# A change to a kernel

A Trainium2 kernel in raw Bass. Each change is traced through the code before it is run; then its result is given, and at the end why.

## The inputs

From the reference program:

~~~python
kernel_name = 'mk_perceiver_d2_seqx_r4_79e72f'
~~~

The reference program's inputs, by name, type and shape:

~~~text
x: float32 [1, 128, 512]
ctx_2048: float32 [1, 12544, 512]
mask_BxSx4224_bf0: bool [1, 128, 1056]
L0_xattn_W_fc: float32 [512, 512]
L0_xattn_b_fc: float32 [512]
L0_xattn_W_q: float32 [512, 512]
L0_xattn_b_q: float32 [512]
L0_xattn_W_k: float32 [512, 512]
L0_xattn_b_k: float32 [512]
L0_xattn_W_v: float32 [512, 512, 1, 1]
L0_xattn_b_v: float32 [512]
L0_attn_log_decay: float32 [16]
L0_attn_Wq: float32 [512, 512]
L0_attn_Wk: float32 [512, 512]
L0_attn_Wv: float32 [512, 512]
L0_attn_Wo: float32 [512, 512]
L0_attn_Wg1: float32 [512, 32]
L0_attn_Wg2: float32 [32, 512]
L0_attn_norm_w: float32 [512]
L0_ffn_gate_w: float32 [16, 512]
L0_ffn_w_gate: float32 [16, 512, 352]
L0_ffn_w_up: float32 [16, 512, 352]
L0_ffn_w_down: float32 [16, 352, 512]
L0_ffn_sw_gate: float32 [512, 704]
L0_ffn_sw_up: float32 [512, 704]
L0_ffn_sw_down: float32 [704, 512]
L1_xattn_wq: float32 [512, 512]
L1_xattn_wk: float32 [512, 512]
L1_xattn_wv: float32 [512, 512]
L1_xattn_wo: float32 [512, 512]
L1_attn_W_in: float32 [1024, 512]
L1_attn_W_out: float32 [512, 1024]
L1_attn_A_theta: float32 [2, 512, 16]
L1_attn_B_real: float32 [2, 512, 16]
L1_attn_B_imag: float32 [2, 512, 16]
L1_attn_C_real: float32 [2, 512, 16]
L1_attn_C_imag: float32 [2, 512, 16]
L1_attn_norm_w: float32 [512]
L1_ffn_w_up: float32 [1024, 512]
L1_ffn_w_down: float32 [512, 1024]
~~~

## The kernel

This version passes the check below. Parts that the changes do not touch are left out, as marked.

~~~python
from contextlib import ExitStack
import concourse.bass as bass
from concourse import mybir
ALU = mybir.AluOpType
ACT = mybir.ActivationFunctionType
AX = mybir.AxisListType
F32 = mybir.dt.float32
F32R = mybir.dt.float32r
BF16 = mybir.dt.bfloat16
P = 128
D = 512
KC = D // P
H = 16
DH = D // H
HG = 4
NG = H // HG
CT = 512
EPS = 1e-5
E = 16
TOPK = 4
I = 352
NE = E + 2
# ... lines 23 to 25 left out
I2 = 1024
MAGIC = 12582912.0
I32 = mybir.dt.int32
# ... lines 29 to 31 left out
def perceiver_kernel(nc, x_in, ctx_in, ctxT_in, WfcT_in, WqT_in, WkT_in, WvT_in, bcol_in, rows_in,
# ... lines 33 to 35 left out
    NTOK = ctx_in.shape[0]
    FULL = NTOK // CT
    TAIL = NTOK - FULL * CT
    NCH = FULL + 1
    assert TAIL % P == 0 and 0 < TAIL < CT and FULL % 2 == 0
    ctx = ExitStack()
    with ctx:
        def sb(name, shape, dt=F32):
            return ctx.enter_context(nc.sbuf_tensor(name, shape, dt))
        sems = {}
        def S(name):
            if name not in sems:
                sems[name] = ctx.enter_context(nc.semaphore(name))
            return sems[name]
        SC = [ctx.enter_context(nc.psum_tensor(f"scores{j}", [P, 512], F32)) for j in range(4)]
        TB = ctx.enter_context(nc.psum_tensor("turned", [P, 512], F32))
        PVB = ctx.enter_context(nc.psum_tensor("weighted", [P, 512], F32))
        GB = [ctx.enter_context(nc.psum_tensor(f"gemm{j}", [P, 512], F32)) for j in range(2)]
        BANKS = [*SC, TB, PVB, *GB]
        Wfc = [sb(f"wfc_{p}", [P, KC, D], F32R) for p in ("hi", "lo")]
        Wk = [sb(f"wk_{p}", [P, KC, D], F32R) for p in ("hi", "lo")]
        Wv = [sb(f"wv_{p}", [P, KC, D], F32R) for p in ("hi", "lo")]
        cx = [sb(f"ctx_{p}", [P, KC, CT], F32R) for p in ("hi", "lo")]
        sup = [sb(f"sup_{p}", [P, KC, CT], F32R) for p in ("hi", "lo")]
        kk = [sb(f"k_{p}", [P, NG, CT], F32R) for p in ("hi", "lo")]
# ... lines 61 to 64 left out
        def ar(at, *dims):
            n = 1
            for d in dims:
                n *= d
            assert at + n <= AR
            v = arena[:, at:at + n]
            if len(dims) == 2:
                v = v.rearrange("p (a b) -> p a b", a=dims[0])
            if len(dims) == 3:
                v = v.rearrange("p (a b c) -> p a b c", a=dims[0], b=dims[1])
            return v
# ... lines 76 to 83 left out
        ra = ar(12800, D)
        rb = ar(12288, D)
        w32 = {"k": ar(4096, KC, D), "v": ar(6144, KC, D), "fc": ar(8192, KC, D), "q": ar(10240, KC, D)}
        A_w = {"q": ar(0, KC, D), "k": ar(2048, KC, D), "v": ar(6144, KC, D), "o": ar(8704, KC, D)}
        A_g2 = arena[0:DH, 8192:8704]
        A_q, A_k, A_v, A_s = ar(10752, NG, P), ar(11264, NG, P), ar(11776, D), ar(12288, D)
        A_row = ar(12800, D)
        EW = 2 * KC * I + 3 * D
        e_gate = [ar(EW * i, KC, I) for i in range(3)]
        e_up = [ar(EW * i + KC * I, KC, I) for i in range(3)]
# ... lines 94 to 106 stand in the diff
        S_row, S_t = ar(14336, D), ar(13824, D)
# ... lines 108 to 114 stand in the diff
        xT = sb("xT", [P, KC, P])
        bcol = sb("bcol", [P, 3, KC])
        ldb = sb("log_decay", [P, H])
# ... lines 118 to 122 left out
        nb = [sb(f"nbias{i}", [P, H]) for i in range(2)]
# ... lines 124 to 129 left out
        diff = sb("distance", [P, P])
        low = sb("lower", [P, 16, 16])
        wt = sb("route", [P, NE])
        pr = sb("route_probs", [P, E])
        c1 = sb("cols", [P, H])
# ... lines 135 to 152 left out
        def ge(eng, sem, value):
            if isinstance(value, int) and value <= 0:
                return
            eng.wait_ge(sem, value)
# ... lines 157 to 169 left out
        def _(sp):
            def load(dst, src, name):
                sp.dma_start(dst, src).then_inc(S(name), 16)
            def load_w(dst, src, name):
                load(dst, src.rearrange("(c p) n -> p c n", p=P), name)
# ... lines 175 to 187 stand in the diff
            for r, part in enumerate((kk[0], kk[1], kk[0])):
# ... lines 189 to 225 left out
            sp.wait_ge(S("ctx_lo_ready"), NCH)
            load_w(A_w["q"], A_Wq, "a_wq")
            sp.wait_ge(S("sup_lo_ready"), KC * NCH)
            load_w(A_w["k"], A_Wk, "a_wk")
            sp.wait_ge(S("pv_done"), NG * FULL)
# ... lines 231 to 239 stand in the diff
                sp.dma_start(e_gate[i], one(eg_in).rearrange("(c p) n -> p c n", p=P)).then_inc(name, 16)
# ... lines 241 to 244 left out
            sp.wait_ge(S("a_projected"), 2)
# ... lines 246 to 252 stand in the diff
                    sp.wait_ge(S("down_done"), i * 3 + k + 1)
# ... lines 254 to 316 stand in the diff
                    .then_inc(S("ctx_lo_ready"), 1)
            def body(s, n_proj, n_att, n_prev, odd=None, n_next=CT):
                c = s + 1
                if n_proj:
                    for f in range(KC):
                        pool.wait_ge(S("sup_hi_ready"), KC * c + f + 1)
# ... lines 323 to 330 stand in the diff
            pool.wait_ge(S("decays_ready"), H)
            dv = decayT.rearrange("p j g c -> p (j g) c")
            pool.affine_select(out=dv, in_=dv, compare_op=ALU.is_ge, fill=0.0, base=0,
                               pattern=[[0, H], [1, P]], channel_multiplier=-1).then_inc(S("decays_masked"), 1)
# ... lines 335 to 337 left out
                body(i * 2 + 2, CT, CT, CT, 0)
# ... lines 339 to 344 stand in the diff
                    pool.dma_start(dbg[n], xa[:]).then_inc(S("dbg"), 16)
# ... lines 346 to 367 stand in the diff
                        .then_inc(S("decays_ready"), 1)
            def evacuate(c, u, n):
                act.wait_ge(S("gemm_done"), NU * c + u + 1)
                bank = GB[u % 2]
                if u < 4:
                    ge(act, S("sup_lo_ready"), KC * (c - 1) + u + 1)
                    act.activation(sup32[:, u, 0:n], bank[:, 0:n], ACT.Relu,
                                   bias=bcol[:, 0, u:u + 1]).then_inc(S("unit_evacuated"), 1)
                elif u < 8:
# ... lines 377 to 381 left out
                    act.activation(kk[0][:, g, 0:n], bank[:, 0:n], ACT.Identity,
                                   bias=bcol[:, 2, g:g + 1]).then_inc(S("unit_evacuated"), 1)
                else:
                    t = u - 8
# ... lines 386 to 392 stand in the diff
                par = s % 2 if isinstance(s, int) else odd
                parity["c"] = 1 - par
                c = s + 1
                for g in range(NG):
                    first = isinstance(c, int) and c == 0
# ... lines 398 to 455 left out
            expert_turned(15, 0)
# ... lines 457 to 475 stand in the diff
        @block.tensor
        def _(pe):
# ... lines 478 to 481 left out
            pe.wait_ge(S("ident_ready"), 1)
# ... lines 483 to 500 left out
            def projection(c, u, n, order=None):
# ... lines 502 to 506 left out
                if u < 4:
# ... lines 508 to 512 left out
                    mms = [(bank[:, 0:n], Wfc[a][:, d, cols], cx[b][:, d, 0:n])
                           for d in range(KC) for a, b in ((0, 0), (0, 1), (1, 0))]
                elif u < 8:
                    cols = slice((u - 4) * P, (u - 3) * P)
# ... lines 517 to 530 stand in the diff
# ... lines 531 to 617 left out
            def product(bank, lhs, rhs, n=D):
                for c in range(KC):
                    last = pe.matmul(bank[:, 0:n], lhs[:, c, :], rhs[:, c, :], start=(c == 0), stop=(c == KC - 1))
                return last
            def product_T(bank, w, x):
                for m in range(KC):
                    for c in range(KC):
                        last = pe.matmul(bank[:, m * P:(m + 1) * P], w[:, c, m * P:(m + 1) * P], x[:, c, :],
                                         start=(c == 0), stop=(c == KC - 1))
                return last
# ... lines 628 to 631 left out
            product_T(SC[0], A_w["q"], xT[:]).then_inc(S("a_projected"), 1)
            pe.wait_ge(S("a_wk"), 16)
            product_T(SC[1], A_w["k"], xT[:]).then_inc(S("a_projected"), 1)
            pe.wait_ge(S("a_wv"), 16)
            product(SC[2], xT[:], A_w["v"]).then_inc(S("a_projected"), 1)
            pe.wait_ge(S("small_weights"), 32)
            for c in range(KC):
                last = pe.matmul(SC[3][0:DH, 0:P], A_g1[:, c, :], xT[:, c, :], start=(c == 0), stop=(c == KC - 1))
            last.then_inc(S("a_g1_done"), 1)
# ... lines 641 to 647 stand in the diff
                    rows = slice(DH * j, DH * j + DH)
                    last = pe.matmul(AB[j][:, g * P:(g + 1) * P], A_k[rows, g, :], A_q[rows, g, :],
# ... lines 650 to 656 stand in the diff
            last.then_inc(S("a_o_done"), 1)
# ... lines 658 to 664 stand in the diff
            pe.wait_ge(S("xT_ready"), 3)
            product(SC[3], xT[:], E_g[:], E).then_inc(S("logits_done"), 1)
            UB = [SC[3], PVB, GB[0]]
            def gate_up(e, k, n):
# ... lines 669 to 673 left out
                product(UB[k], xT[:], e_up[k], I).then_inc(S("gate_up_done"), 1)
# ... lines 675 to 703 left out
# ... lines 704 to 756 stand in the diff
            pe.wait_ge(S("c_wo"), 16)
            product(SC[2], xT[:], C_w["o"]).then_inc(S("c_out_done"), 1)
# ... lines 759 to 768 left out
            pe.wait_ge(S("s_wout"), 16)
# ... lines 770 to 772 left out
            def total(n):
# ... lines 774 to 798 stand in the diff
            last.then_inc(S("ffn_done"), 1)
        @block.vector
        def _(dve):
# ... lines 802 to 816 left out
            def layernorm(dst, src, name):
                link(dve.bn_stats(stat[:], src))
                link(dve.bn_aggr(mv[:], stat[:]))
# ... lines 820 to 827 stand in the diff
                    dve.wait_ge(S("dbg"), 16 * i)
            dve.memset(nb1[1][:], 1e30)
# ... lines 830 to 833 left out
# ... lines 834 to 845 stand in the diff
            dve.tensor_copy(xT[:], TB[:].rearrange("p (c n) -> p c n", c=KC)).then_inc(S("refT_ready"), 1)
            def ctx_hi(c, n):
                dve.wait_ge(S("ctx_loaded"), 16 * (c + 1))
                ge(dve, S("gemm_done"), NU * (c - 1) + 4)
# ... lines 850 to 856 stand in the diff
                dve.wait_ge(S("q_hi_ready"), NG)
                for m in range(NG):
                    dve.scalar_tensor_tensor(out=kk[1][:, m, 0:P], in0=SC[1][:, m * P:(m + 1) * P],
                                             scalar=bcol[:, 1, m:m + 1], in1=kk[0][:, m, 0:P],
                                             op0=ALU.add, op1=ALU.subtract).then_inc(S("q_lo_ready"), 1)
            def unit(c, u, n):
                if u < 4:
                    dve.wait_ge(S("unit_evacuated"), NU * c + u + 1)
                    dve.tensor_copy(sup[0][:, u, 0:n], sup32[:, u, 0:n]).then_inc(S("sup_hi_ready"), 1)
                elif u < 8:
                    g = u - 4
                    dve.wait_ge(S("unit_evacuated"), NU * c + u + 1)
                    dve.scalar_tensor_tensor(out=kk[1][:, g, 0:n], in0=GB[u % 2][:, 0:n],
                                             scalar=bcol[:, 2, g:g + 1], in1=kk[0][:, g, 0:n],
                                             op0=ALU.add, op1=ALU.subtract).then_inc(S("k_lo_ready"), 1)
# ... lines 872 to 937 left out
            def norm_and_turn(i, bank):
                layernorm(xn[:], xa[:], "xn_ready")
                dve.wait_ge(S("xn_turned"), i + 1)
                dve.tensor_copy(xT[:], bank[:].rearrange("p (c n) -> p c n", c=KC)).then_inc(S("xT_ready"), 1)
            def flat(v):
                return v.rearrange("p a b -> p (a b)")
            norm_and_turn(1, TB)
            def silu(dst, bank, n):
                dve.wait_ge(S("a_tanh"), n)
# ... lines 947 to 954 stand in the diff
                dj = flat(decayT[:, j, :, :])
# ... lines 956 to 961 left out
            link(dve.reduce_sum(c1[:], A_s.rearrange("p (h i) -> p h i", h=H), AX.X))
            link(dve.tensor_scalar(c1[:], c1[:], 1.0 / DH, EPS, ALU.mult, ALU.add))
# ... lines 964 to 976 stand in the diff
            link(dve.reduce_max(c1[:, 0:1], SC[3][:, 0:E], AX.X))
            dve.tensor_scalar(c1[:, 0:1], c1[:, 0:1], -1.0, None, ALU.mult).then_inc(S("route_nmax_ready"), 1)
# ... lines 979 to 997 left out
            def hidden(e, k):
                dve.wait_ge(S("mid_tanh"), e + 1)
                dve.tensor_scalar(mid[k], mid[k], 0.5, 0.5, ALU.mult, ALU.add).then_inc(S("mid_sigmoid"), 1)
# ... lines 1001 to 1009 left out
            dve.wait_ge(S("down_done"), NE)
# ... lines 1011 to 1024 stand in the diff
                dve.wait_ge(S("c_max_done"), c + 1)
                dve.scalar_tensor_tensor(out=nb1[odd][:], in0=q1[:], scalar=-SCALE1, in1=nb1[1 - odd][:],
                                         op0=ALU.mult, op1=ALU.min).then_inc(S("c_nbias_low"), 1)
# ... lines 1028 to 1036 stand in the diff
                dve.wait_ge(S("c_pv_done"), c + 1)
# ... lines 1038 to 1064 stand in the diff
            dve.wait_ge(S("s_xi_done"), 1)
# ... lines 1066 to 1070 left out
            link(dve.tensor_tensor(xa[:], xa[:], xn[:], ALU.add))
# ... lines 1072 to 1078 stand in the diff
            snapshot(5)
# ... lines 1080 to 1094 left out
            def quantize(n, name):
                y = had[1][:, 0:n]
                link(dve.tensor_reduce(q1[:], y, AX.X, ALU.max, apply_absolute_value=True))
                link(dve.tensor_scalar(q1[:], q1[:], 1e-5, None, ALU.max))
                link(dve.reciprocal(c1[:, 0:1], q1[:]))
                link(dve.tensor_scalar(c1[:, 0:1], c1[:, 0:1], 127.0, None, ALU.mult))
                link(dve.tensor_scalar(y, y, c1[:, 0:1], MAGIC, ALU.mult, ALU.add))
                link(dve.tensor_scalar(y, y, -MAGIC, 127.0, ALU.add, ALU.min))
                dve.tensor_scalar(y, y, -127.0, None, ALU.max).then_inc(S(name), 1)
            def ternary(w, parts, i, name):
                w2 = flat(w)
                link(dve.reciprocal(wri[:, i:i + 1], wsc[:, i:i + 1]))
                link(dve.tensor_scalar(w2, w2, wri[:, i:i + 1], MAGIC, ALU.mult, ALU.add))
                link(dve.tensor_scalar(w2, w2, -MAGIC, 1.0, ALU.add, ALU.min))
                for p, (dst, src) in enumerate(parts):
                    last = dve.tensor_scalar(dst, src, -1.0, None, ALU.max)
                last.then_inc(S(name), 1)
            def mean_abs(w, i, name):
# ... lines 1113 to 1116 left out
                link(dve.tensor_scalar(wsc[:, i:i + 1], SC[3][:, i:i + 1], 1.0 / (D * I2), 1e-5, ALU.mult, ALU.max))
# ... lines 1118 to 1129 stand in the diff
            for half in range(2):
                last = dve.tensor_scalar(had[1][:, half * D:(half + 1) * D], GB[half][:], c2[:, 0:1], 0.0,
                                         ALU.mult, ALU.max)
# ... lines 1133 to 1150 stand in the diff
    g = lambda name: np.ascontiguousarray(np.asarray(a[name]))
# ... lines 1152 to 1154 left out
    Wv = np.asarray(a["L0_xattn_W_v"]).reshape(D, D)
# ... lines 1156 to 1177 left out
def kernel(**inputs):
# ... lines 1179 to 1183 left out
    for name, a in _layout(inputs):
        arrays[f"in_{name}"] = a
        args.append(nc.dram_tensor(f"in_{name}", a.shape, _mybir.dt.from_np(a.dtype), kind="ExternalInput").ap())
# ... lines 1187 to 1190 left out
~~~

## The check

Each version is built for the chip and then run in the instruction-level simulator with its race detector on. The run must end, and the outputs must be finite and agree with the reference within bounds. A version can fail by a data race, a semaphore race, a deadlock, NaN or inf, wrong values, a read of memory that it has not written, or a refusal by the build. The simulator fills memory that was never written with NaN and refuses most reads of bytes that still belong to an earlier tile. The race detector takes semaphore waits and drains, with what follows from them, as order. Queue order serves between TensorE's matmuls and transposes, except in the row-tile case below; on another engine it does not order a compute instruction's write after an earlier compute instruction's read, whatever the distance. It also counts as data races, when nothing orders them, two engines on one PSUM bank and 32-partition quadrant, reads included; two matmuls from different row tiles of one tiling mode into one bank and quadrant; and two Pool instructions in which different Q7 cores both read or both write the same 16 partitions, the cores being counted from each operand's start partition. A wait on an engine's compute instruction covers its earlier compute instructions. Most reads of SBUF or PSUM bytes last written under another tensor's name are refused, padding included.

## Change 1, to the kernel above

~~~diff
--- before.py
+++ after.py
@@ -94,13 +94,14 @@
         e_down = [ar(EW * i + 2 * KC * I, 3, D) for i in range(3)]
         mid = [ar(3 * EW + I * i, I) for i in range(3)]
         midT = [ar(3 * EW + 3 * I + 3 * P * i, 3, P) for i in range(3)]
-        C_w = {"q": ar(0, KC, D), "k": ar(2048, KC, D), "v": ar(4352, KC, D), "o": ar(6400, KC, D)}
-        C_ctx = [ar(0, KC, D), ar(2048, KC, D)]
-        C_ctxT = [ar(8704, KC, CT), ar(10752, KC, CT)]
-        C_v, C_k = ar(4352, D), ar(4864, KC, P)
+        C_w = {"q": ar(0, KC, D), "k": ar(8704, KC, D), "v": ar(10752, KC, D), "o": ar(8704, KC, D)}
+        C_ctx = [ar(6400, KC, D), ar(0, KC, D)]
+        C_ctxT = [ar(2048, KC, CT), ar(4352, KC, CT)]
         C_p = [ar(12800, CT), ar(13312, CT)]
-        C_pT = [ar(13824, CT), ar(14336, CT)]
-        C_q = ar(14848, KC, P)
+        C_v, C_q, C_k = ar(13824, D), ar(14336, KC, P), ar(14848, KC, P)
+        C_Tparts, C_parts = [cx, Wfc], [sup, Wk]
+        C_pparts = [[kk[x][:, i, :] for x in range(2)] for i in range(2)]
+        C_qparts = [Wv[x][:, :, 0:P] for x in range(2)]
         S_b, S_c = ar(5376, 2, NC8, DS), ar(5632, 2, NC8, DS)
         S_in, S_out = ar(8704, KC, I2), ar(0, NC8, D)
         S_y = ar(12800, NC8, P)
@@ -108,7 +109,6 @@
         U32, D32 = ar(4096, KC, I2), ar(8704, NC8, D)
         had = [ar(12800, I2), ar(13824, I2)]
         ident = sb("ident", [P, P])
-        identb = sb("identb", [P, P], BF16)
         ones = sb("ones", [P, P])
         xa = sb("xa", [P, D])
         xn = sb("xn", [P, D])
@@ -175,13 +175,13 @@
             load(xa[:], x_in, "x_loaded")
             load_w(w32["fc"], WfcT_in, "wfc_loaded")
             load_w(ctx32, ctxT_in[:, 0:CT], "ctx_loaded")
-            load(ra, rows_in[0, :].partition_broadcast(P), "bfc_row_loaded")
-            load(bcol[:], bcol_in, "bcol_loaded")
+            load(ra, rows_in[0, :].partition_broadcast(P), "biases_loaded")
+            load(bcol[:], bcol_in, "biases_loaded")
             load_w(w32["q"], WqT_in, "wq_loaded")
             load_w(w32["k"], WkT_in, "wk_loaded")
             load_w(w32["v"], WvT_in, "wv_loaded")
-            load(rb, rows_in[1, :].partition_broadcast(P), "bv_row_loaded")
-            load(ldb[:], ld_in.partition_broadcast(P), "ld_loaded")
+            load(rb, rows_in[1, :].partition_broadcast(P), "bv_decay_loaded")
+            load(ldb[:], ld_in.partition_broadcast(P), "bv_decay_loaded")
             sp.wait_ge(S("q_hi_ready"), NG)
             sp.wait_ge(S("q_lo_ready"), NG)
             qs = qstack[:].rearrange("p (g j) n -> p g j n", j=HG)
@@ -231,9 +231,9 @@
             load_w(A_w["v"], A_Wv, "a_wv")
             sp.wait_ge(S("weighted_read"), NCH)
             load(A_g2, A_Wg2, "a_g2")
-            load_w(A_w["o"], A_Wo, "a_wo")
+            load_w(A_w["o"], A_Wo, "a_out_weights")
             sp.wait_ge(S("rescaled"), NCH)
-            load(A_row, rows_in[2, :].partition_broadcast(P), "a_row")
+            load(A_row, rows_in[2, :].partition_broadcast(P), "a_out_weights")
             def load_expert(e, i):
                 one = (lambda w: w[e]) if isinstance(e, int) else (lambda w: w[bass.ds(e, 1)].squeeze(0))
                 name = S(f"expert_loaded{i}")
@@ -246,7 +246,7 @@
             load_expert(0, 0)
             sp.wait_ge(S("a_gate_done"), 1)
             load_expert(1, 1)
-            sp.wait_ge(S("x2_ready"), 1)
+            sp.wait_ge(S("x_ready"), 1)
             load_expert(2, 2)
             with sp.Fori(0, NE // 3 - 1) as i:
                 for k in range(3):
@@ -254,63 +254,67 @@
                     load_expert(i * 3 + (k + 3), k)
             sp.wait_ge(S("down_done"), NE - 2)
             load_w(C_w["q"], C_wqT, "c_wq")
+            load_w(C_ctxT[0], ctxT_in[:, 0:CT], "c_ctxT_loaded0")
+            sp.wait_ge(S("down_done"), NE - 1)
+            load_w(C_ctxT[1], ctxT_in[:, CT:2 * CT], "c_ctxT_loaded1")
+            load_w(C_ctx[0], ctx_in[0:CT, :], "c_ctx_loaded0")
+            sp.wait_ge(S("down_done"), NE)
             load_w(C_w["k"], C_wkT, "c_wk")
-            sp.wait_ge(S("down_done"), NE - 1)
             load_w(C_w["v"], C_wvT, "c_wv")
-            load_w(C_w["o"], C_woT, "c_wo")
-            sp.wait_ge(S("down_done"), NE)
+            sp.wait_ge(S("c_projected"), 1)
+            load_w(C_ctx[1], ctx_in[CT:2 * CT, :], "c_ctx_loaded1")
             def load_ctx(c, n, odd):
                 at = c * CT
                 sl = slice(at, at + n) if isinstance(at, int) else bass.ds(at, n)
-                ge(sp, S("c_scores_done"), c - 1)
+                sp.wait_ge(S("c_ctxT_lo"), c - 1)
                 sp.dma_start(C_ctxT[odd][:, :, 0:n], ctxT_in[:, sl].rearrange("(c p) n -> p c n", p=P))\
                     .then_inc(S(f"c_ctxT_loaded{odd}"), 16)
-                ge(sp, S("c_pv_done"), c - 1)
-                if isinstance(c, int) and c == 0:
-                    sp.wait_ge(S("c_qkv_done"), 1)
+                sp.wait_ge(S("c_ctx_lo"), c - 1)
                 sp.dma_start(C_ctx[odd][:, 0:n // P, :], ctx_in[sl, :].rearrange("(t p) d -> p t d", p=P))\
                     .then_inc(S(f"c_ctx_loaded{odd}"), 16)
-            load_ctx(0, CT, 0)
-            load_ctx(1, CT, 1)
-            load(S_b, S_B, "s_bc")
-            load(S_c, S_C, "s_bc")
-            with sp.Fori(0, (FULL - 2) // 2) as i:
-                load_ctx(i * 2 + 2, CT, 0)
-                load_ctx(i * 2 + 3, CT, 1)
+            load_ctx(2, CT, 0)
+            load_ctx(3, CT, 1)
+            sp.wait_ge(S("c_projected"), 2)
+            load_w(C_w["o"], C_woT, "c_wo")
+            with sp.Fori(0, (FULL - 4) // 2) as i:
+                load_ctx(i * 2 + 4, CT, 0)
+                load_ctx(i * 2 + 5, CT, 1)
             load_ctx(FULL, TAIL, 0)
+            sp.wait_ge(S("c_ctxT_lo"), NCH)
+            sp.wait_ge(S("c_ctx_lo"), NCH)
             sp.wait_ge(S("c_scores_done"), NCH)
+            load_w(S_out, S_WoutT, "s_wout")
+            load(S_b, S_B, "s_small")
+            load(S_c, S_C, "s_small")
+            sp.wait_ge(S("c_out_done"), 1)
             load_w(S_in, S_WinT, "s_win")
-            sp.wait_ge(S("c_pv_done"), NCH)
-            load_w(S_out, S_WoutT, "s_wout")
-            load(S_row, rows_in[3, :].partition_broadcast(P), "s_row")
-            sp.wait_ge(S("x4_ready"), 1)
+            load(S_row, rows_in[3, :].partition_broadcast(P), "s_small")
+            sp.wait_ge(S("x_ready"), 2)
             sp.wait_ge(S("coef_ready"), 1)
             load_w(U32, up_in, "up_loaded")
             sp.wait_ge(S("s_xi_done"), 1)
             load_w(D32, down_in, "down_loaded")
-            sp.wait_ge(S("x6_ready"), 1)
+            sp.wait_ge(S("x_ready"), 3)
             sp.dma_start(out, xa[:]).then_inc(S("stored"), 16)
             sp.wait_ge(S("stored"), 16)
         @block.gpsimd
         def _(pool):
-            pool.memset(ident[:], 0.0).then_inc(S("ident_zero"), 1)
-            pool.wait_ge(S("ident_zero"), 1)
+            pool.memset(ident[:], 0.0).then_inc(S("pool_linked"), 1)
+            pool.wait_ge(S("pool_linked"), 1)
             pool.affine_select(out=ident[:], in_=ident[:], compare_op=ALU.not_equal, fill=1.0, base=0,
                                pattern=[[-1, P]], channel_multiplier=1).then_inc(S("ident_ready"), 1)
-            pool.iota(diff[:].bitcast(I32), pattern=[[1, P]], base=0, channel_multiplier=-1).then_inc(S("iota_ready"), 1)
-            pool.wait_ge(S("iota_ready"), 1)
-            pool.tensor_copy(diff[:], diff[:].bitcast(I32)).then_inc(S("distance_float"), 1)
-            pool.wait_ge(S("distance_float"), 1)
+            pool.iota(diff[:].bitcast(I32), pattern=[[1, P]], base=0, channel_multiplier=-1).then_inc(S("pool_linked"), 1)
+            pool.wait_ge(S("pool_linked"), 2)
+            pool.tensor_copy(diff[:], diff[:].bitcast(I32)).then_inc(S("pool_linked"), 1)
+            pool.wait_ge(S("pool_linked"), 3)
             pool.tensor_scalar(diff[:], diff[:], 0.0, None, ALU.max).then_inc(S("distance_ready"), 1)
-            pool.memset(ones[:], 1.0).then_inc(S("ones_ready"), 1)
-            pool.memset(low[:], 1.0).then_inc(S("low_ones"), 1)
-            pool.wait_ge(S("low_ones"), 1)
+            pool.memset(ones[:], 1.0)
+            pool.memset(low[:], 1.0).then_inc(S("pool_linked"), 1)
+            pool.wait_ge(S("pool_linked"), 4)
             pool.affine_select(out=low[:], in_=low[:], compare_op=ALU.is_gt, fill=0.0, base=0,
                                pattern=[[1, 16], [-1, 16]], channel_multiplier=0).then_inc(S("low_ready"), 1)
-            pool.wait_ge(S("ident_ready"), 1)
-            pool.tensor_copy(identb[:], ident[:]).then_inc(S("identb_ready"), 1)
-            pool.wait_ge(S("wk_hi_ready"), 1)
-            pool.tensor_tensor(Wk[1][:], w32["k"], Wk[0][:], ALU.subtract).then_inc(S("wk_lo_ready"), 1)
+            pool.wait_ge(S("w_hi_ready"), 2)
+            pool.tensor_tensor(Wk[1][:], w32["k"], Wk[0][:], ALU.subtract).then_inc(S("w_lo_ready"), 1)
             def ctx_lo(c, n):
                 pool.wait_ge(S("ctx_hi_ready"), c + 1)
                 pool.tensor_tensor(cx[1][:, :, 0:n], ctx32[:, :, 0:n], cx[0][:, :, 0:n], ALU.subtract)\
@@ -323,8 +327,8 @@
                         pool.tensor_tensor(sup[1][:, f, 0:n_proj], sup32[:, f, 0:n_proj], sup[0][:, f, 0:n_proj],
                                            ALU.subtract).then_inc(S("sup_lo_ready"), 1)
                     if isinstance(c, int) and c == 0:
-                        pool.wait_ge(S("wv_hi_ready"), 1)
-                        pool.tensor_tensor(Wv[1][:], w32["v"], Wv[0][:], ALU.subtract).then_inc(S("wv_lo_ready"), 1)
+                        pool.wait_ge(S("w_hi_ready"), 3)
+                        pool.tensor_tensor(Wv[1][:], w32["v"], Wv[0][:], ALU.subtract).then_inc(S("w_lo_ready"), 1)
                     if n_next:
                         ctx_lo(c + 1, n_next)
             body(-1, CT, 0, 0)
@@ -339,6 +343,14 @@
             body(FULL - 3, CT, CT, CT)
             body(FULL - 2, CT, CT, CT, n_next=TAIL)
             body(FULL - 1, TAIL, CT, CT, n_next=0)
+            def c_ctxT_lo(c, n, odd):
+                pool.wait_ge(S("c_ctxT_hi"), c + 1)
+                pool.tensor_tensor(C_Tparts[odd][1][:, :, 0:n], C_ctxT[odd][:, :, 0:n], C_Tparts[odd][0][:, :, 0:n],
+                                   ALU.subtract).then_inc(S("c_ctxT_lo"), 1)
+            with pool.Fori(0, FULL // 2) as i:
+                c_ctxT_lo(i * 2, CT, 0)
+                c_ctxT_lo(i * 2 + 1, CT, 1)
+            c_ctxT_lo(FULL, TAIL, 0)
             if dbg is not None:
                 for n in range(len(dbg)):
                     pool.wait_ge(S(f"snap{n + 1}"), 1)
@@ -346,22 +358,22 @@
         @block.scalar
         def _(act):
             act.wait_ge(S("wfc_loaded"), 16)
-            act.activation(Wfc[0][:], w32["fc"], ACT.Copy).then_inc(S("wfc_hi_ready"), 1)
+            act.activation(Wfc[0][:], w32["fc"], ACT.Copy).then_inc(S("w_hi_ready"), 1)
             act.wait_ge(S("ctx_loaded"), 16)
             act.activation(cx[0][:], ctx32, ACT.Copy).then_inc(S("ctx_hi_ready"), 1)
             act.wait_ge(S("wk_loaded"), 16)
-            act.activation(Wk[0][:], w32["k"], ACT.Copy).then_inc(S("wk_hi_ready"), 1)
-            act.wait_ge(S("bcol_loaded"), 16)
+            act.activation(Wk[0][:], w32["k"], ACT.Copy).then_inc(S("w_hi_ready"), 1)
+            act.wait_ge(S("biases_loaded"), 32)
             def wv_hi():
                 act.wait_ge(S("wv_loaded"), 16)
-                act.activation(Wv[0][:], w32["v"], ACT.Copy).then_inc(S("wv_hi_ready"), 1)
+                act.activation(Wv[0][:], w32["v"], ACT.Copy).then_inc(S("w_hi_ready"), 1)
             def q_hi():
                 act.wait_ge(S("q_done"), 1)
                 for m in range(NG):
                     act.activation(kk[0][:, m, 0:P], SC[1][:, m * P:(m + 1) * P], ACT.Identity,
                                    bias=bcol[:, 1, m:m + 1]).then_inc(S("q_hi_ready"), 1)
             def decays():
-                act.wait_ge(S("ld_loaded"), 16)
+                act.wait_ge(S("bv_decay_loaded"), 32)
                 act.wait_ge(S("distance_ready"), 1)
                 for h in range(H):
                     act.activation(decayT[:, h % HG, h // HG, :], diff[:], ACT.Exp, scale=ldb[:, h:h + 1])\
@@ -386,7 +398,7 @@
                     if not unit_live(u, n):
                         return
                     if isinstance(c, int) and c <= 1:
-                        act.wait_ge(S("wk_lo_ready" if c == 0 else "wv_lo_ready"), 1)
+                        act.wait_ge(S("w_lo_ready"), c + 1)
                     ge(act, S("pv_done"), NG * (c - 1))
                     act.activation(vv_of(c)[:, t, :], bank[:, :], ACT.Copy).then_inc(S("unit_evacuated"), 1)
             def body(s, n_proj, n_att, n_prev, odd=None):
@@ -457,19 +469,47 @@
             expert_tanh(17, 2)
             expert_turned(16, 1)
             expert_turned(17, 2)
-            def attend(c, n, odd, first=False):
+            def c_ctxT_hi(c, n, odd, fills):
+                act.wait_ge(S(f"c_ctxT_loaded{odd}"), fills * 16)
+                ge(act, S("c_scores_done"), c - 1)
+                act.activation(C_Tparts[odd][0][:, :, 0:n], C_ctxT[odd][:, :, 0:n], ACT.Copy)\
+                    .then_inc(S("c_ctxT_hi"), 1)
+            def c_ctx_hi(c, n, odd, fills):
+                act.wait_ge(S(f"c_ctx_loaded{odd}"), fills * 16)
+                ge(act, S("c_pv_done"), c - 1)
+                act.activation(C_parts[odd][0][:, 0:n // P, :], C_ctx[odd][:, 0:n // P, :], ACT.Copy)\
+                    .then_inc(S("c_ctx_hi"), 1)
+            def attend(c, n, odd):
                 act.wait_ge(S("c_nbias_ready"), c + 1)
                 ge(act, S("c_turn_done"), c - 1)
                 act.activation(C_p[odd][:, 0:n], SC[odd][:, 0:n], ACT.Exp, bias=nb1[odd][:], scale=SCALE1,
                                accum_out=lc1[odd][:]).then_inc(S("c_exp_done"), 1)
                 act.activation(f1[odd][:], df1[:], ACT.Exp).then_inc(S("c_factor_ready"), 1)
+            act.wait_ge(S("down_done"), NE)
+            c_ctxT_hi(0, CT, 0, 1)
+            act.wait_ge(S("c_projected"), 1)
+            act.activation(C_qparts[0], SC[2][:].rearrange("p (c n) -> p c n", c=KC), ACT.Copy)\
+                .then_inc(S("c_q_hi"), 1)
+            c_ctxT_hi(1, CT, 1, 1)
+            c_ctx_hi(0, CT, 0, 1)
             attend(0, CT, 0)
+            c_ctxT_hi(2, CT, 0, 2)
+            c_ctx_hi(1, CT, 1, 1)
             attend(1, CT, 1)
+            c_ctxT_hi(3, CT, 1, 2)
+            c_ctx_hi(2, CT, 0, 2)
             attend(2, CT, 0)
             with act.Fori(0, FULL // 2 - 2) as i:
+                c_ctxT_hi(i * 2 + 4, CT, 0, i + 3)
+                c_ctx_hi(i * 2 + 3, CT, 1, i + 2)
                 attend(i * 2 + 3, CT, 1)
+                c_ctxT_hi(i * 2 + 5, CT, 1, i + 3)
+                c_ctx_hi(i * 2 + 4, CT, 0, i + 3)
                 attend(i * 2 + 4, CT, 0)
+            c_ctxT_hi(FULL, TAIL, 0, FULL // 2 + 1)
+            c_ctx_hi(FULL - 1, CT, 1, FULL // 2)
             attend(FULL - 1, CT, 1)
+            c_ctx_hi(FULL, TAIL, 0, FULL // 2 + 1)
             attend(FULL, TAIL + P, 0)
             act.wait_ge(S("s_out_done"), 1)
             act.activation(S_t, SC[2][:], ACT.Square, accum_out=c1[:, 0:1]).then_inc(S("s_squares"), 1)
@@ -517,14 +557,14 @@
                     if u == 4:
                         pe.wait_ge(S("sup_hi_ready"), KC * (c + 1) - 1)
                         if isinstance(c, int) and c == 0:
-                            pe.wait_ge(S("wk_lo_ready"), 1)
+                            pe.wait_ge(S("w_lo_ready"), 1)
                     mms = [(bank[:, 0:n], Wk[a][:, d, cols], sup[b][:, d, 0:n])
                            for ds in (range(KC - 1), (KC - 1,)) for a, b in ((0, 0), (1, 0)) for d in ds]
                     mms += [(bank[:, 0:n], Wk[0][:, d, cols], sup[1][:, d, 0:n]) for d in range(KC)]
                 else:
                     cols = slice((u - 8) * P, (u - 7) * P)
                     if u == 8 and isinstance(c, int) and c == 0:
-                        pe.wait_ge(S("wv_lo_ready"), 1)
+                        pe.wait_ge(S("w_lo_ready"), 2)
                     mms = [(bank[:, :], sup[a][:, d, cols], Wv[b][:, d, :])
                            for d in range(KC) for a, b in ((0, 0), (0, 1), (1, 0))]
                 which = range(12) if order is None else range(6 * order, 6 * order + 6)
@@ -641,7 +681,7 @@
             pe.wait_ge(S("a_g1T_ready"), 1)
             pe.wait_ge(S("a_g2"), 16)
             pe.matmul(TB[:], A_g1T[:], A_g2, start=True, stop=True).then_inc(S("a_gate_done"), 1)
-            pe.wait_ge(S("a_k_ready"), 1)
+            pe.wait_ge(S("a_silu_done"), 1)
             AB = [GB[0], GB[1], PVB, SC[3]]
             for g in range(NG):
                 for j in range(HG):
@@ -650,7 +690,7 @@
                                      start=True, stop=True)
             last.then_inc(S("a_scores_done"), 1)
             pe.wait_ge(S("a_decayed"), HG)
-            pe.wait_ge(S("a_v_ready"), 1)
+            pe.wait_ge(S("a_silu_done"), 2)
             for h in range(H):
                 last = pe.matmul(SC[1][:, h * DH:(h + 1) * DH], decayT[:, h % HG, h // HG, :],
                                  A_v[:, h * DH:(h + 1) * DH], start=True, stop=True)
@@ -658,7 +698,7 @@
             pe.wait_ge(S("a_normed"), 1)
             turn4(SC[2], xn[:], "a_turned")
             pe.wait_ge(S("a_oT_ready"), 1)
-            pe.wait_ge(S("a_wo"), 16)
+            pe.wait_ge(S("a_out_weights"), 32)
             product(TB, xT[:], A_w["o"]).then_inc(S("a_out_done"), 1)
             pe.wait_ge(S("xn_ready"), 3)
             turn4(SC[0], xn[:], "xn_turned")
@@ -704,53 +744,61 @@
             turn4(TB, xn[:], "xn_turned")
             pe.wait_ge(S("xT_ready"), 4)
             pe.wait_ge(S("c_wq"), 16)
-            product_T(SC[0], C_w["q"], xT[:]).then_inc(S("c_q_done"), 1)
-            pe.wait_ge(S("c_wk"), 16)
-            product_T(SC[1], C_w["k"], xT[:]).then_inc(S("c_k_done"), 1)
-            pe.wait_ge(S("c_wv"), 16)
-            product(SC[2], xT[:], C_w["v"]).then_inc(S("c_qkv_done"), 1)
-            pe.wait_ge(S("c_qkv_ready"), 3)
-            def c_scores(c, n, odd, fills):
-                pe.wait_ge(S(f"c_ctxT_loaded{odd}"), fills * 16)
+            product_T(SC[2], C_w["q"], xT[:]).then_inc(S("c_projected"), 1)
+            TT = [TB, GB[0]]
+            VB = [PVB, GB[1]]
+            THREE = ((0, 0), (1, 0), (0, 1))
+            def c_scores(c, n, odd):
+                pe.wait_ge(S("c_ctxT_lo"), c + 1)
                 ge(pe, S("c_exp_done"), c - 1)
-                for d in range(KC):
-                    last = pe.matmul(SC[odd][:, 0:n], C_q[:, d, :], C_ctxT[odd][:, d, 0:n],
-                                     start=(d == 0), stop=(d == KC - 1))
                 if n < CT:
+                    pe.wait_ge(S("c_qkv_ready"), 3)
                     for d in range(KC):
-                        last = pe.matmul(SC[odd][:, n:n + P], C_q[:, d, :], C_k[:, d, :],
-                                         start=(d == 0), stop=(d == KC - 1))
+                        pe.matmul(SC[odd][:, n:n + P], C_q[:, d, :], C_k[:, d, :],
+                                  start=(d == 0), stop=(d == KC - 1))
+                for i, (a, b) in enumerate(THREE):
+                    for d in range(KC):
+                        last = pe.matmul(SC[odd][:, 0:n], C_qparts[a][:, d, :], C_Tparts[odd][b][:, d, 0:n],
+                                         start=(i == 0 and d == 0), stop=(i == 2 and d == KC - 1))
                 last.then_inc(S("c_scores_done"), 1)
-            def c_values(c, n, odd, fills):
+            def c_turn(c, n, odd):
                 nt = n // P + (1 if n < CT else 0)
                 pe.wait_ge(S("c_exp_done"), c + 1)
                 ge(pe, S("c_pT_ready"), c - 1)
                 for t in range(nt):
                     last = pe.transpose(TT[odd][:, t * P:(t + 1) * P], C_p[odd][:, t * P:(t + 1) * P], ident[:])
                 last.then_inc(S("c_turn_done"), 1)
+            def c_values(c, n, odd):
                 pe.wait_ge(S("c_pT_ready"), c + 1)
-                pe.wait_ge(S(f"c_ctx_loaded{odd}"), fills * 16)
+                pe.wait_ge(S("c_ctx_lo"), c + 1)
                 ge(pe, S("c_summed"), c - 1)
-                for t in range(nt):
-                    v = C_ctx[odd][:, t, :] if t < n // P else C_v
-                    last = pe.matmul(VB[odd][:], C_pT[odd][:, t * P:(t + 1) * P], v, start=(t == 0), stop=(t == nt - 1))
+                mms = [(C_pparts[odd][a][:, t * P:(t + 1) * P], C_parts[odd][b][:, t, :])
+                       for a, b in THREE for t in range(n // P)]
+                if n < CT:
+                    mms.append((diff[:], C_v))
+                for i, (l, r) in enumerate(mms):
+                    last = pe.matmul(VB[odd][:], l, r, start=(i == 0), stop=(i == len(mms) - 1))
                 last.then_inc(S("c_pv_done"), 1)
-            TT = [TB, GB[0]]
-            VB = [PVB, GB[1]]
-            def c_pair(c, fills):
-                c_scores(c + 1, CT, 1, fills)
-                c_values(c, CT, 0, fills)
-                c_scores(c + 2, CT, 0, fills + 1)
-                c_values(c + 1, CT, 1, fills)
-            c_scores(0, CT, 0, 1)
-            c_pair(0, 1)
+            def c_chunk(c, odd):
+                c_turn(c, CT, odd)
+                c_scores(c + 1, CT, 1 - odd)
+                c_values(c, CT, odd)
+            pe.wait_ge(S("c_q_parts"), 1)
+            c_scores(0, CT, 0)
+            pe.wait_ge(S("c_wk"), 16)
+            product_T(SC[3], C_w["k"], xT[:]).then_inc(S("c_projected"), 1)
+            pe.wait_ge(S("c_wv"), 16)
+            product(SC[2], xT[:], C_w["v"]).then_inc(S("c_projected"), 1)
+            for c in range(3):
+                c_chunk(c, c % 2)
             with pe.Fori(0, FULL // 2 - 2) as i:
-                c_pair(i * 2 + 2, i + 2)
-            c_scores(FULL - 1, CT, 1, FULL // 2)
-            c_values(FULL - 2, CT, 0, FULL // 2)
-            c_scores(FULL, TAIL, 0, FULL // 2 + 1)
-            c_values(FULL - 1, CT, 1, FULL // 2)
-            c_values(FULL, TAIL, 0, FULL // 2 + 1)
+                c_chunk(i * 2 + 3, 1)
+                c_chunk(i * 2 + 4, 0)
+            c_turn(FULL - 1, CT, 1)
+            c_scores(FULL, TAIL, 0)
+            c_values(FULL - 1, CT, 1)
+            c_turn(FULL, TAIL, 0)
+            c_values(FULL, TAIL, 0)
             pe.wait_ge(S("c_normed"), 1)
             turn4(SC[1], xn[:], "c_o_turned")
             pe.wait_ge(S("c_oT_ready"), 1)
@@ -774,25 +822,25 @@
                 pe.wait_ge(S("abs_sums"), n + 1)
                 pe.matmul(SC[3][:, n:n + 1], ones[:], wab[:, n:n + 1], start=True, stop=True)\
                     .then_inc(S("abs_total"), 1)
-            pe.wait_ge(S("up_quantized"), 1)
+            pe.wait_ge(S("quantized"), 1)
             for c in range(KC):
                 last = pe.transpose(SC[0][:, c * P:(c + 1) * P], had[1][:, c * P:(c + 1) * P], ident[:])
-            last.then_inc(S("up_turned"), 1)
+            last.then_inc(S("quantized_turned"), 1)
             total(0)
-            pe.wait_ge(S("up_qT_ready"), 1)
-            pe.wait_ge(S("up_ternary"), 1)
+            pe.wait_ge(S("qT_ready"), 1)
+            pe.wait_ge(S("ternary_ready"), 1)
             for half in range(2):
                 for c in range(KC):
                     last = pe.matmul(GB[half][:], cx[0][:, c, 0:P], Wfc[half][:, c, :],
                                      start=(c == 0), stop=(c == KC - 1))
             last.then_inc(S("up_done"), 1)
-            pe.wait_ge(S("down_quantized"), 1)
+            pe.wait_ge(S("quantized"), 2)
             for m in range(NC8):
                 last = pe.transpose(SC[m // 4][:, (m % 4) * P:(m % 4 + 1) * P], had[1][:, m * P:(m + 1) * P], ident[:])
-            last.then_inc(S("down_turned"), 1)
+            last.then_inc(S("quantized_turned"), 1)
             total(1)
-            pe.wait_ge(S("down_qT_ready"), 1)
-            pe.wait_ge(S("down_ternary"), 1)
+            pe.wait_ge(S("qT_ready"), 2)
+            pe.wait_ge(S("ternary_ready"), 2)
             for m in range(NC8):
                 last = pe.matmul(TB[:], sup[m // 4][:, m % 4, 0:P], Wk[m // 4][:, m % 4, :],
                                  start=(m == 0), stop=(m == NC8 - 1))
@@ -820,8 +868,7 @@
                 link(dve.tensor_scalar(mv[:, 1:2], mv[:, 1:2], EPS, None, ALU.add))
                 inverse_sqrt(rstd[:], mv[:, 1:2])
                 dve.tensor_scalar(dst, src, mv[:, 0:1], rstd[:, 0:1], ALU.subtract, ALU.mult).then_inc(S(name), 1)
-            for b, v in ((nb[1], 1e30),):
-                dve.memset(b[:], v).then_inc(S("nbias_start"), 1)
+            dve.memset(nb[1][:], 1e30)
             def snapshot(i):
                 if dbg is not None and len(dbg) >= i:
                     dve.memset(q1[:], 0.0).then_inc(S(f"snap{i}"), 1)
@@ -834,12 +881,12 @@
             layernorm(xn[:], xa[:], "xn_ready")
             dve.wait_ge(S("xn_turned"), 1)
             dve.tensor_copy(xT[:], TB[:].rearrange("p (c n) -> p c n", c=KC)).then_inc(S("xT_ready"), 1)
-            dve.wait_ge(S("wfc_hi_ready"), 1)
+            dve.wait_ge(S("w_hi_ready"), 1)
             dve.tensor_tensor(Wfc[1][:], w32["fc"], Wfc[0][:], ALU.subtract).then_inc(S("wfc_lo_ready"), 1)
             dve.wait_ge(S("ctx_hi_ready"), 1)
             dve.tensor_tensor(cx[1][:], ctx32, cx[0][:], ALU.subtract).then_inc(S("ctx_lo_ready"), 1)
             dve.wait_ge(S("ref_done"), 1)
-            dve.wait_ge(S("bfc_row_loaded"), 16)
+            dve.wait_ge(S("biases_loaded"), 32)
             link(dve.tensor_tensor(xn[:], SC[0][:], ra, ALU.add))
             dve.tensor_scalar(xn[:], xn[:], 0.0, None, ALU.max).then_inc(S("ref_ready"), 1)
             dve.wait_ge(S("ref_turned"), 1)
@@ -850,7 +897,7 @@
                 dve.tensor_copy(cx[0][:, :, 0:n], ctx32[:, :, 0:n]).then_inc(S("ctx_hi_ready"), 1)
             dve.wait_ge(S("ref_ready"), 1)
             link(dve.tensor_tensor(xa[:], xa[:], xn[:], ALU.add))
-            dve.wait_ge(S("bv_row_loaded"), 16)
+            dve.wait_ge(S("bv_decay_loaded"), 32)
             link(dve.tensor_tensor(xa[:], xa[:], rb, ALU.add))
             dve.memset(oT, 0.0)
             def q_lo():
@@ -947,8 +994,8 @@
                 link(dve.tensor_scalar(dst, dst, 0.5, 0.5, ALU.mult, ALU.add))
                 return dve.tensor_tensor(dst, dst, bank[:], ALU.mult)
             link(silu(flat(A_q), SC[0], 1))
-            silu(flat(A_k), SC[1], 2).then_inc(S("a_k_ready"), 1)
-            silu(A_v, SC[2], 3).then_inc(S("a_v_ready"), 1)
+            silu(flat(A_k), SC[1], 2).then_inc(S("a_silu_done"), 1)
+            silu(A_v, SC[2], 3).then_inc(S("a_silu_done"), 1)
             dve.wait_ge(S("a_scores_done"), 1)
             dve.wait_ge(S("decays_masked"), 1)
             for j, bank in enumerate((GB[0], GB[1], PVB, SC[3])):
@@ -964,13 +1011,13 @@
             inverse_sqrt(c2[:], c1[:])
             x3 = xn[:].rearrange("p (h i) -> p h i", h=H)
             link(dve.tensor_tensor(x3, x3, c2[:].unsqueeze(2).broadcast_to([P, H, DH]), ALU.mult))
-            dve.wait_ge(S("a_row"), 16)
+            dve.wait_ge(S("a_out_weights"), 32)
             dve.tensor_tensor(xn[:], xn[:], A_row, ALU.mult).then_inc(S("a_normed"), 1)
             dve.wait_ge(S("a_turned"), 1)
             dve.tensor_copy(xT[:], SC[2][:].rearrange("p (c n) -> p c n", c=KC)).then_inc(S("a_oT_ready"), 1)
             dve.wait_ge(S("a_out_done"), 1)
             link(dve.tensor_tensor(xa[:], xa[:], TB[:], ALU.add))
-            dve.memset(c1[:, 0:1], 0.0).then_inc(S("x2_ready"), 1)
+            dve.memset(c1[:, 0:1], 0.0).then_inc(S("x_ready"), 1)
             snapshot(2)
             norm_and_turn(2, SC[0])
             dve.wait_ge(S("logits_done"), 1)
@@ -1011,14 +1058,17 @@
             link(dve.tensor_tensor(xa[:], xa[:], GB[1][:], ALU.add))
             snapshot(3)
             norm_and_turn(3, TB)
-            dve.wait_ge(S("c_q_done"), 1)
-            dve.tensor_copy(flat(C_q), SC[0][:]).then_inc(S("c_qkv_ready"), 1)
-            dve.wait_ge(S("c_qkv_done"), 1)
-            dve.tensor_copy(flat(C_k), SC[1][:]).then_inc(S("c_qkv_ready"), 1)
-            dve.tensor_copy(C_v, SC[2][:]).then_inc(S("c_qkv_ready"), 1)
+            dve.wait_ge(S("c_q_hi"), 1)
+            dve.tensor_tensor(C_qparts[1], SC[2][:].rearrange("p (c n) -> p c n", c=KC), C_qparts[0],
+                              ALU.subtract).then_inc(S("c_q_parts"), 1)
+            dve.tensor_copy(flat(C_q), SC[2][:]).then_inc(S("c_qkv_ready"), 1)
             link(dve.memset(xn[:], 0.0))
             TT = [TB, GB[0]]
             VB = [PVB, GB[1]]
+            def c_ctx_lo(c, n, odd):
+                dve.wait_ge(S("c_ctx_hi"), c + 1)
+                dve.tensor_tensor(C_parts[odd][1][:, 0:n // P, :], C_ctx[odd][:, 0:n // P, :],
+                                  C_parts[odd][0][:, 0:n // P, :], ALU.subtract).then_inc(S("c_ctx_lo"), 1)
             def running_max(c, n, odd):
                 dve.wait_ge(S("c_scores_done"), c + 1)
                 dve.reduce_max(q1[:], SC[odd][:, 0:n], AX.X).then_inc(S("c_max_done"), 1)
@@ -1028,9 +1078,16 @@
                 dve.wait_ge(S("c_nbias_low"), c + 1)
                 ge(dve, S("c_factor_ready"), c)
                 dve.tensor_tensor(df1[:], nb1[odd][:], nb1[1 - odd][:], ALU.subtract).then_inc(S("c_nbias_ready"), 1)
-            def summed(c, n, odd):
+            def turned(c, n, odd):
                 dve.wait_ge(S("c_turn_done"), c + 1)
-                dve.tensor_copy(C_pT[odd][:, 0:n], TT[odd][:, 0:n]).then_inc(S("c_pT_ready"), 1)
+                hi, lo = C_pparts[odd]
+                dve.tensor_copy(hi[:, 0:n], TT[odd][:, 0:n]).then_inc(S("c_pT_hi"), 1)
+                dve.wait_ge(S("c_pT_hi"), c + 1)
+                last = dve.tensor_tensor(lo[:, 0:n], TT[odd][:, 0:n], hi[:, 0:n], ALU.subtract)
+                if n < CT:
+                    last = dve.tensor_copy(diff[:], TT[odd][:, n:n + P])
+                last.then_inc(S("c_pT_ready"), 1)
+            def summed(c, odd):
                 dve.wait_ge(S("c_factor_ready"), c + 1)
                 dve.scalar_tensor_tensor(out=ls1[:], in0=ls1[:], scalar=f1[odd][:], in1=lc1[odd][:],
                                          op0=ALU.mult, op1=ALU.add)
@@ -1038,27 +1095,37 @@
                 dve.scalar_tensor_tensor(out=xn[:], in0=xn[:], scalar=f1[odd][:], in1=VB[odd][:],
                                          op0=ALU.mult, op1=ALU.add).then_inc(S("c_summed"), 1)
                 dve.wait_ge(S("c_summed"), c + 1)
+            def c_chunk(c, odd):
+                turned(c, CT, odd)
+                running_max(c + 1, CT, 1 - odd)
+                c_ctx_lo(c + 1, CT, 1 - odd)
+                summed(c, odd)
             running_max(0, CT, 0)
-            with dve.Fori(0, (FULL - 2) // 2) as i:
-                running_max(i * 2 + 1, CT, 1)
-                summed(i * 2, CT, 0)
-                running_max(i * 2 + 2, CT, 0)
-                summed(i * 2 + 1, CT, 1)
-            running_max(FULL - 1, CT, 1)
-            summed(FULL - 2, CT, 0)
+            c_ctx_lo(0, CT, 0)
+            dve.wait_ge(S("c_projected"), 2)
+            dve.tensor_copy(flat(C_k), SC[3][:]).then_inc(S("c_qkv_ready"), 1)
+            dve.wait_ge(S("c_projected"), 3)
+            dve.tensor_copy(C_v, SC[2][:]).then_inc(S("c_qkv_ready"), 1)
+            c_chunk(0, 0)
+            with dve.Fori(0, FULL // 2 - 1) as i:
+                c_chunk(i * 2 + 1, 1)
+                c_chunk(i * 2 + 2, 0)
+            turned(FULL - 1, CT, 1)
             running_max(FULL, TAIL + P, 0)
-            summed(FULL - 1, CT, 1)
-            summed(FULL, TAIL + P, 0)
+            c_ctx_lo(FULL, TAIL, 0)
+            summed(FULL - 1, 1)
+            turned(FULL, TAIL, 0)
+            summed(FULL, 0)
             link(dve.reciprocal(ls1[:], ls1[:]))
             dve.tensor_scalar(xn[:], xn[:], ls1[:], None, ALU.mult).then_inc(S("c_normed"), 1)
             dve.wait_ge(S("c_o_turned"), 1)
             dve.tensor_copy(xT[:], SC[1][:].rearrange("p (c n) -> p c n", c=KC)).then_inc(S("c_oT_ready"), 1)
             dve.wait_ge(S("c_out_done"), 1)
             link(dve.tensor_tensor(xa[:], xa[:], SC[2][:], ALU.add))
-            dve.memset(c1[:, 0:1], 0.0).then_inc(S("x4_ready"), 1)
+            dve.memset(c1[:, 0:1], 0.0).then_inc(S("x_ready"), 1)
             snapshot(4)
             norm_and_turn(4, TB)
-            dve.wait_ge(S("s_bc"), 32)
+            dve.wait_ge(S("s_small"), 48)
             link(dve.tensor_tensor(S_b, S_b, S_c, ALU.mult))
             link(dve.tensor_tensor(S_b[:, 0, :, :], S_b[:, 0, :, :], S_b[:, 1, :, :], ALU.subtract))
             dve.reduce_sum(coef[:], S_b[:, 0, :, :], AX.X).then_inc(S("coef_ready"), 1)
@@ -1072,7 +1139,7 @@
             dve.wait_ge(S("s_squares"), 1)
             link(dve.tensor_scalar(c1[:, 0:1], c1[:, 0:1], 1.0 / D, F32_EPS, ALU.mult, ALU.add))
             inverse_sqrt(c2[:, 0:1], c1[:, 0:1])
-            dve.wait_ge(S("s_row"), 16)
+            dve.wait_ge(S("s_small"), 48)
             link(dve.scalar_tensor_tensor(out=xn[:], in0=SC[2][:], scalar=c2[:, 0:1], in1=S_row,
                                           op0=ALU.mult, op1=ALU.mult))
             link(dve.tensor_tensor(xa[:], xa[:], xn[:], ALU.add))
@@ -1118,12 +1185,12 @@
             layernorm(xn[:], xa[:], "xn_ready")
             dve.wait_ge(S("xn_ready"), 6)
             hadamard(xn[:], D)
-            quantize(D, "up_quantized")
-            dve.wait_ge(S("up_turned"), 1)
+            quantize(D, "quantized")
+            dve.wait_ge(S("quantized_turned"), 1)
             dve.tensor_copy(cx[0][:, :, 0:P], SC[0][:].rearrange("p (c n) -> p c n", c=KC))\
-                .then_inc(S("up_qT_ready"), 1)
+                .then_inc(S("qT_ready"), 1)
             mean_abs(U32, 0, "up_loaded")
-            ternary(U32, [(Wfc[i][:], U32[:, :, i * D:(i + 1) * D]) for i in range(2)], 0, "up_ternary")
+            ternary(U32, [(Wfc[i][:], U32[:, :, i * D:(i + 1) * D]) for i in range(2)], 0, "ternary_ready")
             link(dve.tensor_tensor(c2[:, 0:1], q1[:], wsc[:, 0:1], ALU.mult))
             link(dve.tensor_scalar(c2[:, 0:1], c2[:, 0:1], 1.0 / 127.0, None, ALU.mult))
             dve.wait_ge(S("up_done"), 1)
@@ -1133,18 +1200,18 @@
             link(last)
             link(dve.tensor_tensor(U32[:, 0, :], had[1], had[1], ALU.mult))
             hadamard(U32[:, 0, :], I2)
-            quantize(I2, "down_quantized")
-            dve.wait_ge(S("down_turned"), 1)
+            quantize(I2, "quantized")
+            dve.wait_ge(S("quantized_turned"), 2)
             for half in range(2):
                 last = dve.tensor_copy(sup[half][:, :, 0:P], SC[half][:].rearrange("p (c n) -> p c n", c=KC))
-            last.then_inc(S("down_qT_ready"), 1)
+            last.then_inc(S("qT_ready"), 1)
             mean_abs(D32, 1, "down_loaded")
-            ternary(D32, [(Wk[i][:], D32[:, KC * i:KC * i + KC, :]) for i in range(2)], 1, "down_ternary")
+            ternary(D32, [(Wk[i][:], D32[:, KC * i:KC * i + KC, :]) for i in range(2)], 1, "ternary_ready")
             link(dve.tensor_tensor(c2[:, 0:1], q1[:], wsc[:, 1:2], ALU.mult))
             link(dve.tensor_scalar(c2[:, 0:1], c2[:, 0:1], 1.0 / 127.0, None, ALU.mult))
             dve.wait_ge(S("ffn_done"), 1)
             dve.scalar_tensor_tensor(out=xa[:], in0=TB[:], scalar=c2[:, 0:1], in1=xa[:],
-                                     op0=ALU.mult, op1=ALU.add).then_inc(S("x6_ready"), 1)
+                                     op0=ALU.mult, op1=ALU.add).then_inc(S("x_ready"), 1)
 def _layout(a):
     import numpy as np
     t = lambda name: np.ascontiguousarray(np.asarray(a[name]).T)
~~~

### Trace

1. Hunks in order.
- Arena map: C_w k/v/o, C_ctx, C_ctxT, C_v/C_q/C_k move. C_pT goes. New hi/lo parts lie in cx/Wfc (ctxT), sup/Wk (ctx), kk (p), Wv (q).
- identb goes.
- SP: merged names `biases_loaded`, `bv_decay_loaded`, `a_out_weights`, `x_ready`, `s_small`. New load order for section C.
- Pool: `pool_linked` chain, `w_hi_ready`/`w_lo_ready`, `ones_ready` and `identb_ready` gone, new c_ctxT_lo loop.
- ScalarE: merged waits, c_ctxT_hi, c_ctx_hi, c_q_hi.
- TensorE: merged waits. The q product goes to SC[2], k to SC[3], v to SC[2]. Three-term scores and values, with turn split out.
- VectorE: `nbias_start` gone, C_q parts, c_ctx_lo, turned/summed, `quantized`, `qT_ready`, `ternary_ready`, `x_ready`.

2. Arena against experts. EW = 2*4*352 + 1536 = 4352, so the slots are 0..4352, 4352..8704 and 8704..13056. `down_done` NE-2 = 16 frees slot 0 (expert 15): q takes 0..2048 and C_ctxT[0] takes 2048..4096, both inside. NE-1 = 17 frees slot 1: C_ctxT[1] takes 4352..6400 and C_ctx[0] takes 6400..8448, inside. NE frees slot 2 for k 8704..10752 and v 10752..12800. C_ctx[1] at 0..2048 follows `c_projected` 1, after q was read. C_w["o"] overlies k and follows `c_projected` 2. The highest end is 14848+512 = 15360, the old end too.

3. Merged load counts. `biases_loaded` is awaited at 32 by ScalarE and VectorE: two DMAs, full count. `bv_decay_loaded` is 32 and `a_out_weights` is 32 in both readers. `s_small` has S_b, S_c and S_row, hence 48. The S_row load follows `c_out_done`, which does not depend on the `s_small` wait, so no cycle forms.

4. Merged engine counts. `w_hi_ready`: ScalarE increments for Wfc (1), Wk (2), Wv (3). VectorE waits 1, Pool waits 2 and 3. `w_lo_ready`: Pool gives Wk 1, Wv 2; TensorE waits 1 and 2, and ScalarE waits c+1. `x_ready` 1, 2, 3 all come from VectorE in order. `quantized` and `qT_ready` count the same way. Uses of the removed names inside left-out lines cannot be seen.

5. `ones` without its own increment: the memset precedes Pool's next `pool_linked` and `ctx_lo_ready` increments. A wait on a later Pool instruction covers it, and TensorE reads ones only at the end. The `nb[1]` memset has VectorE links after it.

6. SP loads in C. load_ctx(2) waits `c_ctxT_lo` >= 1, which implies chunk 0 was read by ScalarE and Pool. It then waits `c_ctx_lo` >= 1 for C_ctx[0]. load_ctx(3) waits 2 and 2. Middle trip c = 4: waits 3, so chunk 2 in slot 0 was read. Last c = FULL waits FULL-1, so chunk FULL-2 was read. Each loaded semaphore has one DMA in flight, and fills 1, 2, i+3 match even and odd slots.

7. Can the C pipeline lock? ScalarE does T0, q, T1, ctx0, attend 0, T2, ctx1, attend 1. T2 needs scores 0 and the second fill of slot 0, which needs only c_ctxT_lo 1. ctx1 needs the load after `c_projected` 1. VectorE c_chunk(0) needs c_turn 0, scores 1 and c_ctx_hi 2, all produced without it. ctx2 needs pv 1, whose inputs pT 1 and ctx_lo 1 come first. Steady trips repeat with offset 2. No cycle.

8. WAR on parts. c_ctxT_hi(c) waits `c_scores_done` c-1, so scores(c-2) has read both halves, and Pool writes after that hi. c_ctx_hi(c) waits `c_pv_done` c-1 likewise. turned(c) follows summed(c-1), which waited `c_pv_done` c. TT reuse waits `c_pT_ready` c-1.

9. Tail bank. The k columns n..n+P are finished before the second `start` in SC[0]. The Trainium skill's PSUM page says first_mm clears bits and not data, so those columns survive. Values end with diff × C_v, fp32 on both sides, accumulated without start. diff is written before the `c_pT_ready` increment on the same queue.

10. SC[2] now carries two products. TensorE: `product_T(SC[2], C_w["q"], xT[:])` gives `c_projected` 1. ScalarE reads SC[2] and increments `c_q_hi`. VectorE waits it, then issues:
 - `dve.tensor_tensor(C_qparts[1], SC[2]...` incrementing `c_q_parts`;
 - `dve.tensor_copy(flat(C_q), SC[2][:]).then_inc(S("c_qkv_ready"), 1)`.
Two VectorE reads of SC[2], then. What holds TensorE's `product(SC[2], xT[:], C_w["v"])` behind the second?

11. TensorE's waits after the q product: `c_q_parts` 1, then in c_scores(0) `c_ctxT_lo` 1, with `ge(c_exp_done, -1)` skipped and the `c_qkv_ready` wait only inside `if n < CT`. Then `c_wk` 16 and `c_wv` 16. `c_q_parts` covers the subtraction and what VectorE did before it, not the copy after. `c_ctxT_lo` 1 comes from Pool behind ScalarE's c_ctxT_hi(0), which depends on `down_done` and a DMA. `c_wk` and `c_wv` are DMAs gated by `down_done` NE. product and product_T hold no waits. None of these reaches the C_q copy.

12. So the v product writes bank SC[2], all 128 partitions, while VectorE's C_q copy may still read it. The PSUM page treats TensorE write with VectorE read on one bank and quadrant as a collision. In time, twelve score matmuls and the k product lie between, but no semaphore does, and the stated detector takes only waits and drains as order. The removed `pe.wait_ge(S("c_qkv_ready"), 3)` used to stand before all of this.

13. Other banks: SC[3] for k is read by VectorE after `c_projected` 2 and not rewritten until `total`, late. C_v's copy of SC[2] waits `c_projected` 3, and `c_qkv_ready` 3 precedes the tail. GB[1] and TB were last read by VectorE before `xT_ready` 4.

14. Weighing: counts, arena and pipeline order close. One pair stays unordered on every schedule: VectorE's C_q copy out of SC[2] against TensorE's v product into SC[2]. Values would probably still be right, so the forecast is a data race on that PSUM bank, reported early in section C.

Verdict before the run: it fails with a data race (chance of passing: 9 in 100).

### Result

The version failed with a data race.

~~~text
PsumBankConflict: PSUM bank conflict (core 0): PE WRITE(scores2) and the earlier DVE READ(scores2) both use PSUM bank 2, partitions 0-31, and nothing orders them: the earlier instruction is DVE instruction #1770 and engine PE is only synchronized with DVE instructions through #1769.
Prior Instruction I-5698 : DVE TensorCopy out=[dt.float32@arena_set+14336:[[15360, 128], [1, 512]]] in=[dt.float32@scores2_set:[[512, 128], [1, 512]]]  update:S[c_qkv_ready]++1
Current Instruction I-3897 :  PE Matmult wait:S[c_wv]>=16 out=[dt.float32@scores2_set:[[512, 128], [1, 512]]] in=[dt.float32@arena_set+10752:[[15360, 128], [1, 512]], dt.float32@xT_set:[[512, 128], [1, 128]]] start_tensor_calc=True stop_tensor_calc=False tile_size=(128, 128) tile_position=(0, 0) 
~~~

## Trying a fix

Steps 10 to 12 found this fault. DVE #1770 is the `flat(C_q)` copy out of scores2. PE is synchronized only through #1769, the subtraction behind `c_q_parts`. The V product needs a wait for `c_qkv_ready` at 1, just before its first write to SC[2].

~~~diff
--- before.py
+++ after.py
@@ -789,4 +789,5 @@
             product_T(SC[3], C_w["k"], xT[:]).then_inc(S("c_projected"), 1)
             pe.wait_ge(S("c_wv"), 16)
+            pe.wait_ge(S("c_qkv_ready"), 1)
             product(SC[2], xT[:], C_w["v"]).then_inc(S("c_projected"), 1)
             for c in range(3):
~~~

The first `c_qkv_ready` increment belongs to the C_q copy, so the wait orders the V product after that read. The copy needs only the q product and `c_q_hi`, so no cycle forms. Later increments come from the same VectorE queue, and the tail's wait for 3 still holds. What remains is a fault that this early one hid, in the rewritten attention pipeline, its values or a left-out line. Chance of passing: 85 in 100.

The patched version passed the check.

The pass confirms that the one wait orders the C_q copy before the V product, and that no second fault appears in this check; the patched version was not run on a chip. It cures the fault and adds only the order needed, giving up just the V product's freedom to run beside that copy. Moving the C_q copy ahead of the subtraction, so that `c_q_parts` covers it, would also serve, but it would put the copy before the first scores.

## Why change 1 failed

The stated check counts two engines on one PSUM bank and quadrant as a race unless a wait or a drain orders them. Before the change q went to SC[0] and v to SC[2], so v never overwrote q's bank. The Trainium skill's PSUM page calls such an overlap a hardware error with wrong data. On a chip, 16 k matmuls also stand in between, so an actual overlap seems unlikely, but nothing excludes it (not run).

The trace in hindsight. The trace's forecast was right. Steps 10 to 12 decided it by listing the TensorE waits between the q and v products and asking which VectorE instruction each one covers.

The recount holds: three terms of four matmuls make twelve, and slots of 4352 end at 13056.

Step 12's last sentence is false for the v product. The old wait for `c_qkv_ready` at 3 stood before the scores but after all three products, so it never guarded the v product; the separate banks did.

Step 7 says that the second fill of slot 0 needs only `c_ctxT_lo` 1. The sync queue issues it after its waits for `down_done` NE and `c_projected` 1 as well; neither wait closes a cycle without snapshots.

Step 7's "No cycle" is false when `dbg` holds two or more entries. VectorE then stops, in `snapshot(2)` at the latest, at `dve.wait_ge(S("dbg"), 16 * i)`. Pool issues its snapshot DMAs only after the `c_ctxT_lo` loop, which needs ScalarE past `down_done` NE and so needs the experts that VectorE has not yet served. The trace missed this, and the patched version still has it. The reported race lies past that point, so the failing run evidently had no `dbg`, and the pass shows nothing about it. A repair would issue the first three snapshot DMAs ahead of that loop.

Step 5, on readers of `ones` and the links, and step 13, on SC[3] staying unwritten until `total`, rested partly on left-out lines. The patched version's pass supports the closings on counts and arena, and on pipeline order apart from the snapshots, in the simulator.

To carry over. When a change puts a second matmul product into a PSUM bank already in use, list every read of the first product and check that what TensorE waits for covers the last read on each engine, directly or through other waits, not only the read whose result TensorE needs.
